# A change to a kernel

A Trainium2 kernel in raw Bass. Each change is traced through the code before it is run; then its result is given, and at the end why.

## The kernel

This version passes the check below. Parts that the changes do not touch are left out, as marked.

~~~python
from contextlib import ExitStack
import concourse.bass as bass
from concourse import mybir
ALU = mybir.AluOpType
ACT = mybir.ActivationFunctionType
AX = mybir.AxisListType
F32 = mybir.dt.float32
F16 = mybir.dt.float16
I32 = mybir.dt.int32
P = 128
HI, LO = 0, 1
PASSES = ((HI, HI), (LO, HI), (HI, LO))
SX = 8.0
SWB = 8.0
SH0 = SX * SWB
SW = 64.0
SWC = 32.0
SH1 = SX * SWC
SA = 512.0
LORA_SCALE = 2.0
EPS_TOPK = 1e-6
FAR = 1e30
def build_program(nc, cond_row, cond_er, xT, x, wc, mask, bias0, router, w0, wbase, bias1, lora_a, lora_b,
                  gate, w1, out):
    _, KT, N = xT.shape
    D = KT * P
    B = cond_er.shape[1]
    G = wc.shape[1]
    E = gate.shape[2]
    S = N // B
    NT = N // P
    TPB = S // P
    PAIRS = E // 2
    PW = 2 * D
    NEXP, WE = w1.shape[1:]
    FT = 3
    F = (WE - FT * D) // (2 * KT)
    FS = [min(P, F - P * f) for f in range(FT)]
    SHARED = NEXP - E
    FLAT = NEXP * WE
    NP = NT
    PIECE = FLAT // NP
    K_TOP = 2
# ... lines 44 to 50 stand in the diff
    with ExitStack() as ctx:
        def sb(name, shape, dt, where=ctx):
            return where.enter_context(nc.sbuf_tensor(name, shape, dt))
        def sem(name):
            return ctx.enter_context(nc.semaphore(name))
        def flat(ap):
            return ap.rearrange("p a b -> p (a b)")
        xs = sb("xs", [P, NT, 2, KT, P], F16)
        hs = sb("hs", [P, 2, KT, N], F16)
        x1 = sb("x1", [P, NT, D], F32)
        w1s = sb("w1s", [P, 2, FLAT], F16)
        wls = sb("wls", [P, B, 2, KT, D], F16)
# ... lines 63 to 65 left out
        ercol = sb("ercol", [P, B], F32)
        b_in = sb("b_in", [P, 2, KT], F32)
        b_sc = sb("b_sc", [P, 2, KT], F32)
        ident = sb("ident", [P, P], F32)
        ident16 = sb("ident16", [P, P], F16)
        before = sb("before", [P, P], F16)
        ones16 = sb("ones16", [P, P], F16)
        zrow = sb("zrow", [P, 2 * D], F16)
        rank_e = sb("rank_e", [P, E], F32)
# ... lines 75 to 80 stand in the diff
        coef = sb("coef", [P, NT, E], F32)
        sel16 = sb("sel16", [P, 2 * NT, E], F16)
        st = sb("st", [P, 9, NT], F32)
        M1, K1, M2, SUM, S2, REC, BIAS, W1, W2 = (st[:, i, :] for i in range(9))
# ... lines 85 to 87 left out
        idx = sb("idx", [P, 2, NT], I32)
# ... lines 89 to 91 left out
        exp_warm = sb("exp_warm", [1, 1], F32)
        l0 = ExitStack()
        w0s = sb("w0s", [P, 2, KT, E * D], F16, l0)
# ... lines 95 to 100 left out
        second = ExitStack()
        piece = sb("piece", [P, 2, PIECE], F32, second)
        la = sb("la", [P, D], F32, second)
        lb = sb("lb", [P, D], F32, second)
        lbw = sb("lbw", [P, 2, D], F32, second)
        wb_in = sb("wb_in", [P, KT * D], F32, second)
        wl = sb("wl", [P, 2, KT * D], F32, second)
# ... lines 108 to 111 left out
        acts = sb("acts", [P, 2, FT, 2, S], F16)
        rows = sb("rows", [P, 2, 2 * D], F16)
        rT = sb("rT", [P, 2, 2, KT, P], F16)
# ... lines 115 to 128 stand in the diff
                 "s_ra s_rx s_rg s_ru s_rsil s_rprod s_rhi s_rlo s_rc s_rcx s_rd s_ry s_cmb").split()
        sm = {n: sem(n) for n in names}
        s_wc = [sem(f"s_wc{c}") for c in range(4)]
        s_xin = [sem(f"s_xin{c}") for c in range(B)]
        s_w0in = [sem(f"s_w0in{c}") for c in range(PAIRS)]
# ... lines 134 to 140 stand in the diff
            o = e * WE + k * 2 * F + g * F + f * P
            return w1s[:, hl, o:o + FS[f]]
        def w_dn(hl, e, f):
            o = e * WE + KT * 2 * F + f * D
# ... lines 145 to 150 stand in the diff
            return not isinstance(i, int) or i >= 2
        def landed(i, par):
# ... lines 153 to 163 left out
        def _(sp):
# ... lines 165 to 195 left out
            def step(s, par):
                if known(s + 4):
                    sp.wait_ge(sm["s_ra"], s + 3)
                    load(s + 4, par)
                if known(s - 1):
                    sp.wait_ge(sm["s_ry"], s)
                    sp.dma_start(slot_out[bass.ds((s - 1) * P, P), :], yb[:, 1 - par]).then_inc(s_yst[1 - par], 16)
            sp.wait_ge(sm["s_scat"], 16 * K_TOP * NT)
# ... lines 204 to 214 stand in the diff
            def link(ins):
                done[0] += 1
                ins.then_inc(sm["s_pool"], 1)
                pool.wait_ge(sm["s_pool"], done[0])
# ... lines 219 to 242 left out
            for i in range(NP):
                pool.wait_ge(sm["s_pcsc"], i + 1)
                nc.gpsimd.tensor_tensor(w1s[:, LO, i * PIECE:(i + 1) * PIECE], piece[:, i % 2],
                                        w1s[:, HI, i * PIECE:(i + 1) * PIECE], ALU.subtract).then_inc(sm["s_pclo"], 1)
            pool.wait_ge(sm["s_zero"], 16)
            pool.wait_ge(sm["s_idx"], 1)
            pool.wait_ge(sm["s_rows"], NT)
            for t in range(NT):
                for k in range(K_TOP):
                    pool.indirect_dma_start(slot_rows, bass.IndirectOffsetOnAxis(idx[:, k, t:t + 1], 0),
                                            xs[:, t].rearrange("p a k n -> p (a k n)"), None).then_inc(sm["s_scat"], 16)
# ... lines 254 to 264 stand in the diff
                for o in range(KT):
                    i = layer * B * KT + c * KT + o
                    act.wait_ge(sm["s_h"], i + 1)
                    nc.scalar.activation(hs[:, HI, o, c * S:(c + 1) * S], bank[4 + i % 2][:], ACT.Identity,
                                         bias=b_sc[:, layer, o:o + 1]).then_inc(sm["s_hhi"], 1)
            def x_hi(c):
                act.wait_ge(s_xin[c], 16)
                nc.scalar.activation(chunk(c, HI), x_in[:, c % 2].rearrange("p k (t n) -> p k t n", n=P), ACT.Copy,
                                     scale=SX).then_inc(sm["s_xhi"], 1)
# ... lines 274 to 306 left out
            w0_hi(0)
            h_hi(0, 2)
# ... lines 309 to 359 stand in the diff
                act.wait_ge(sm["s_gu"], i + 1)
                if i >= 2:
# ... lines 362 to 373 stand in the diff
                    act.wait_ge(sm["s_rg"], i + 1)
                    if again(i):
                        act.wait_ge(sm["s_rprod"], i - 1)
                    nc.scalar.activation(sil[:, q, 0:F], bank[2 * q][:, 0:F], ACT.Silu,
                                         scale=1.0 / (SH1 * SW)).then_inc(sm["s_rsil"], 1)
# ... lines 379 to 381 left out
                    nc.scalar.activation(ract[:, q, HI], prod[:, q, 0:F], ACT.Copy).then_inc(sm["s_rhi"], 1)
                i = s - 1
                if known(i):
                    act.wait_ge(sm["s_rd"], i + 1)
# ... lines 386 to 395 stand in the diff
            done = [0]
            def link(ins):
                done[0] += 1
                ins.then_inc(sm["s_dve"], 1)
                dve.wait_ge(sm["s_dve"], done[0])
            def h_lo(layer, c):
                for o in range(KT):
                    i = layer * B * KT + c * KT + o
                    dve.wait_ge(sm["s_hhi"], i + 1)
                    nc.vector.scalar_tensor_tensor(hs[:, LO, o, c * S:(c + 1) * S], bank[4 + i % 2][:],
                                                   b_sc[:, layer, o:o + 1], hs[:, HI, o, c * S:(c + 1) * S],
                                                   ALU.add, ALU.subtract).then_inc(sm["s_hlo"], 1)
# ... lines 408 to 419 left out
            nc.vector.tensor_scalar(b_sc[:, 1], b_in[:, 1], SH1, None, ALU.mult).then_inc(sm["s_bsc"], 1)
# ... lines 421 to 438 left out
            nc.vector.scalar_tensor_tensor(rs[:, :, LO].rearrange("p a k e -> p a (k e)"),
                                           rin[:].rearrange("p a k e -> p a (k e)"), SW,
                                           rs[:, :, HI].rearrange("p a k e -> p a (k e)"),
                                           ALU.mult, ALU.subtract).then_inc(sm["s_rsp"], 1)
            masked(2)
            wb_lo(1)
            masked(3)
            h_lo(0, 0)
# ... lines 447 to 534 stand in the diff
                link(nc.vector.tensor_scalar(cnt[:], bank[6][:, NT * E:NT * E + E], float(P - 1), None, ALU.add))
                link(nc.vector.tensor_scalar(cnt[:], cnt[:], 7, None, ALU.arith_shift_right))
                link(nc.vector.tensor_copy(scan[:, 0, PAD:], cnt[:]))
                for i, d in enumerate((1, 2, 4)):
                    a, b = scan[:, i % 2], scan[:, (i + 1) % 2]
                    link(nc.vector.tensor_tensor(b[:, PAD:], a[:, PAD:], a[:, PAD - d:PAD - d + E], ALU.add))
                upto = scan[:, 1, PAD:]
                link(nc.vector.tensor_tensor(base[:], upto, cnt[:], ALU.subtract))
                link(nc.vector.scalar_tensor_tensor(t2[:], per_expert(base[:]), float(P), rank, ALU.mult, ALU.add))
                link(nc.vector.tensor_tensor(t1[:], oh1[:], t2[:], ALU.mult))
                link(nc.vector.tensor_reduce(W1, t1[:], AX.X, ALU.add))
# ... lines 546 to 551 stand in the diff
                link(nc.vector.tensor_scalar(tef[:], tef[:], float(E - 1), float(WE), ALU.min, ALU.mult))
                link(nc.vector.tensor_scalar(te[:], tef[:], float(SHARED * WE), None, ALU.add))
                for n, first_tile in enumerate((2, 3, 5, 6)):
# ... lines 555 to 563 stand in the diff
                dve.wait_ge(sm["s_sil"], i + 1)
                if i >= 2:
                    dve.wait_ge(sm["s_alo"], i - 1)
                    dve.wait_ge(sm["s_ahi"], i - 1)
                nc.vector.scalar_tensor_tensor(prod[0:M, i % 2], bank[2 * (i % 2) + 1][0:M],
                                               SA / (SH1 * SW), sil[0:M, i % 2], ALU.mult,
                                               ALU.mult).then_inc(sm["s_prod"], 1)
                dve.wait_ge(sm["s_ahi"], i + 1)
                nc.vector.tensor_tensor(acts[0:M, u % 2, f, LO], prod[0:M, i % 2], acts[0:M, u % 2, f, HI],
                                        ALU.subtract).then_inc(sm["s_alo"], 1)
            def accumulate(u):
                for q in range(TPB):
# ... lines 576 to 598 stand in the diff
                    dve.wait_ge(sm["s_rc"], i + 1)
                    if again(i):
# ... lines 601 to 607 left out
                if known(i):
# ... lines 609 to 611 left out
                    nc.vector.tensor_copy(rT[:, par].rearrange("p a k n -> p (a k n)").bitcast(F32),
                                          bank[4][:, 0:D]).then_inc(sm["s_rx"], 1)
                i = s + 1
                if known(i):
                    dve.wait_ge(sm["s_ru"], i + 1)
                    dve.wait_ge(sm["s_rsil"], i + 1)
                    nc.vector.scalar_tensor_tensor(prod[:, q, 0:F], bank[2 * q + 1][:, 0:F], SA / (SH1 * SW),
                                                   sil[:, q, 0:F], ALU.mult, ALU.mult).then_inc(sm["s_rprod"], 1)
# ... lines 620 to 635 stand in the diff
            def group(out_ap, terms, s=None):
                for i, (l, r) in enumerate(terms):
                    mm = nc.tensor.matmul(out_ap, l, r, start=(i == 0), stop=(i == len(terms) - 1))
                if s is not None:
                    mm.then_inc(sm[s], 1)
                return mm
            for g in range(G):
                if g % 2 == 0:
                    pe.wait_ge(s_wc[g // 2], 16)
                for b in range(2):
                    pe.wait_ge(sm["s_diag"], 2 * g + b + 1)
                    mm = nc.tensor.matmul(bank[6 + b][:], diag[:, b, g], wc_in[:, g], start=(g == 0), stop=(g == G - 1))
# ... lines 648 to 657 left out
            def logits(layer, c):
                pe.wait_ge(sm["s_hlo"], (layer * B + c + 1) * KT)
                for t in range(c * TPB, (c + 1) * TPB):
# ... lines 661 to 667 stand in the diff
                pe.wait_ge(sm["s_wblo"], c + 1)
                project(0, c)
                if c >= 1:
# ... lines 671 to 684 stand in the diff
                    if t >= c * TPB + 2:
                        pe.wait_ge(sm["s_rows"], t - 1)
                    for a in range(2):
                        for k in range(KT):
                            o = (a * KT + k) * P
                            mm = nc.tensor.transpose(bank16[4 + t % 2][:, o:o + P], hs[:, a, k, t * P:(t + 1) * P],
# ... lines 691 to 746 stand in the diff
                mm.then_inc(sm["s_gu"], 1)
            def ranks():
                pe.wait_ge(sm["s_sel"], 1)
                sel = sel16[:].rearrange("p t e -> p (t e)")
                nc.tensor.matmul(bank[6][:, 0:NT * E], before[:], sel[:, NT * E:], start=True, stop=False)
                for d in range(1, NT):
                    nc.tensor.matmul(bank[6][:, 0:NT * E], ones16[:], sel[:, (NT - d) * E:(2 * NT - d) * E],
                                     start=False, stop=(d == NT - 1))
                for t in range(NT, 2 * NT):
                    mm = nc.tensor.matmul(bank[6][:, NT * E:NT * E + E], ones16[:], sel[:, t * E:(t + 1) * E],
# ... lines 757 to 770 stand in the diff
                    skip_runtime_bounds_check_because="the table's entries are clamped where it is made")[1]
            def step(s, par, down_at, gate_at):
                q = 1 - par
                i = s + 2
                if known(i):
# ... lines 776 to 778 left out
                    for a in range(2):
                        for k in range(KT):
                            o = (a * KT + k) * P
                            mm = nc.tensor.transpose(bank16[4][:, o:o + P], rows[:, par, o:o + P], ident16[:])
# ... lines 783 to 792 left out
                if known(i):
                    pe.wait_ge(sm["s_rlo"], i + 1)
                    for f in range(FT):
                        for a in range(2):
                            o = (2 * f + a) * P
                            mm = nc.tensor.transpose(bank16[5][0:FS[f], o:o + P],
                                                     ract[:, par, a, f * P:f * P + FS[f]], ident16[:])
                    mm.then_inc(sm["s_rc"], 1)
                i = s + 2
                if known(i):
                    pe.wait_ge(sm["s_rx"], i + 1)
                    for g, done in enumerate(("s_rg", "s_ru")):
# ... lines 805 to 811 stand in the diff
                gate_at = experts(te[0:1, s + 2:s + 3])[0] if known(s + 2) else None
# ... lines 813 to 819 left out
            for s in range(3 + 2 * LOOPS, TILES + 1):
# ... lines 821 to 829 stand in the diff
           L1_cond_W_base, L1_cond_b_base, L1_cond_As, L1_cond_Bs, L1_ffn_gate_w, L1_ffn_exp_gate,
# ... lines 831 to 834 left out
    Bb, S, D = x.shape
    N, KT = Bb * S, D // P
    E, R, _ = L1_cond_As.shape
    F = L1_ffn_exp_gate.shape[2]
# ... lines 839 to 851 left out
    ins = {
        "cond_row": c(cond_8).reshape(1, -1),
        "cond_er": np.ascontiguousarray(np.repeat(c(cond_8).T, R, axis=0)),
        "xT": by_k(tok.T),
        "x": np.ascontiguousarray(tok.reshape(N // P, P, D).transpose(1, 0, 2)),
        "wc": np.ascontiguousarray(c(L0_cond_weight).reshape(E, D, KT, P).transpose(3, 0, 2, 1).reshape(P, E, KT * D)),
# ... lines 858 to 877 left out
~~~

## The check

Each version is built for the chip and then run in the instruction-level simulator with its race detector on. The run must end, and the outputs must be finite and agree with the reference within bounds. A version can fail by a data race, a semaphore race, a deadlock, NaN or inf, wrong values, a read of memory that it has not written, or a refusal by the build. The simulator fills memory that was never written with NaN and refuses most reads of bytes that still belong to an earlier tile.

## Change 1, to the kernel above

~~~diff
--- before.py
+++ after.py
@@ -44,7 +44,10 @@
     TILES = (N * K_TOP + E * (P - 1)) // P
     PAD = E // 2
     LOOPS = (TILES - 5) // 2
+    TWO = NT // 2
     UN = SHARED * B
+    EARLY = B + 1
+    YR = 8
     w1_flat = w1.rearrange("p e w -> p (e w)")
     slot_rows = nc.dram_tensor("slot_rows", (TILES * P, 2 * D), F16).ap()
     slot_out = nc.dram_tensor("slot_out", (TILES * P, D), F32).ap()
@@ -75,6 +78,7 @@
         tile_no = sb("tile_no", [1, TILES, E], F32)
         t1 = sb("t1", [P, NT, E], F32)
         t2 = sb("t2", [P, NT, E], F32)
+        lg = sb("lg", [P, NT, E], F32)
         ex = sb("ex", [P, NT, E], F32)
         oh1 = sb("oh1", [P, NT, E], F32)
         oh2 = sb("oh2", [P, NT, E], F32)
@@ -115,14 +119,14 @@
         ract = sb("ract", [P, 2, 2, F], F16)
         aT = sb("aT", [P, 2, FT, 2, P], F16)
         yb = sb("yb", [P, 2, D], F32)
-        yg = sb("yg", [P, 4, K_TOP, D], F32)
+        yg = sb("yg", [P, YR, K_TOP, D], F32)
         wc_in = x1[:].rearrange("p a b -> p (a b)").rearrange("p (g w) -> p g w", g=G)
         w0_in = [w1s[:, hl, FLAT - 2 * KT * PW:].bitcast(F32).rearrange("p (k w) -> p k w", k=KT) for hl in range(2)]
         diag_at = FLAT - 2 * KT * PW - 2 * 2 * G * P
         diag = w1s[:, HI, diag_at:diag_at + 2 * 2 * G * P].bitcast(F32).rearrange("p (b g m) -> p b g m", b=2, g=G)
         bank = [ctx.enter_context(nc.psum_tensor(f"bank{i}", [P, 512], F32)) for i in range(8)]
         bank16 = [b[:].bitcast(F16) for b in bank]
-        names = ("s_small s_mask s_xm s_bsc s_lbw s_lora s_wacc s_wbhi s_wblo s_xhi s_xsc s_xlo s_diag s_wbp "
+        names = ("s_lg s_small s_mask s_xm s_bsc s_lbw s_lora s_wacc s_wbhi s_wblo s_xhi s_xsc s_xlo s_diag s_wbp "
                  "s_h s_hhi s_hlo s_w0hi s_w0sc s_w0lo s_wlf s_wlhi s_wllo s_log s_dve s_pool s_exp s_exq s_r0 s_ffn "
                  "s_comb s_bias s_tr s_trhi s_trlo s_pchi s_pcsc s_pclo s_gu s_sil s_prod s_ahi s_alo s_dn s_acc "
                  "s_const s_rsp s_out s_lw s_zero s_rt s_rows s_sel s_rank s_idx s_scat s_w12 "
@@ -134,7 +138,7 @@
         s_piece = [sem(f"s_piece{c}") for c in range(NP)]
         s_row = [sem(f"s_row{c}") for c in range(2)]
         s_yst = [sem(f"s_yst{c}") for c in range(2)]
-        s_yg = [sem(f"s_yg{c}") for c in range(4)]
+        s_yg = [sem(f"s_yg{c}") for c in range(YR)]
         SMALL = 16 * 6
         block = ctx.enter_context(nc.Block())
         def w_gu(hl, e, k, g, f):
@@ -145,6 +149,10 @@
             return w1s[0:FS[f], hl, o:o + D]
         def chunk(c, hl):
             return xs[:, c * TPB:(c + 1) * TPB, hl].rearrange("p t k n -> p k t n")
+        def down_bank(u, q):
+            return bank[4 + (q if u >= 2 else q % 2)]
+        def turned():
+            return bank[6][:, 0:2 * D].rearrange("p (t k n) -> p t k n", t=2, k=KT)
         def known(i):
             return not isinstance(i, int) or 0 <= i < TILES
         def again(i):
@@ -204,11 +212,11 @@
             load(0, 0)
             load(1, 1)
             run_tiles(sp, step, 4)
-            for b in range(B):
-                sp.wait_ge(sm["s_acc"], (UN - B + b + 1) * TPB)
-                sp.wait_ge(sm["s_cmb"], (b + 1) * TPB * K_TOP)
-                sp.dma_start(out[:, b * TPB:(b + 1) * TPB], x1[:, b * TPB:(b + 1) * TPB]).then_inc(sm["s_out"], 16)
-            sp.wait_ge(sm["s_out"], 16 * B)
+            for t in range(0, NT, 2):
+                sp.wait_ge(sm["s_acc"], (UN - B) * TPB + t + 2)
+                sp.wait_ge(sm["s_cmb"], (t + 2) * K_TOP)
+                sp.dma_start(out[:, t:t + 2], x1[:, t:t + 2]).then_inc(sm["s_out"], 16)
+            sp.wait_ge(sm["s_out"], 16 * TWO)
         @block.gpsimd
         def _(pool):
             done = [0]
@@ -254,11 +262,11 @@
             pool.wait_ge(s_yst[0], 16 * ((TILES + 1) // 2))
             pool.wait_ge(s_yst[1], 16 * (TILES // 2))
             for t in range(NT):
-                if t >= 4:
-                    pool.wait_ge(sm["s_cmb"], (t - 3) * K_TOP)
+                if t >= YR:
+                    pool.wait_ge(sm["s_cmb"], (t - YR + 1) * K_TOP)
                 for k in range(K_TOP):
-                    pool.indirect_dma_start(yg[:, t % 4, k], None, slot_out,
-                                            bass.IndirectOffsetOnAxis(idx[:, k, t:t + 1], 0)).then_inc(s_yg[t % 4], 16)
+                    pool.indirect_dma_start(yg[:, t % YR, k], None, slot_out,
+                                            bass.IndirectOffsetOnAxis(idx[:, k, t:t + 1], 0)).then_inc(s_yg[t % YR], 16)
         @block.scalar
         def _(act):
             def h_hi(layer, c):
@@ -309,51 +317,53 @@
             w0_hi(1)
             h_hi(0, 3)
             nc.scalar.activation(exp_warm[:], ident[0:1, 0:1], ACT.Exp)
-            def exps(layer):
-                scale = 1.0 / (SH0 * SW) if layer == 0 else 1.0 / (SH1 * SW)
-                act.wait_ge(sm["s_exq"], layer + 1)
-                nc.scalar.activation(ex[:], ex[:], ACT.Exp, scale=scale).then_inc(sm["s_exp"], 1)
-            exps(0)
+            def exps(n, tiles, scale):
+                act.wait_ge(sm["s_exq"], n + 1)
+                nc.scalar.activation(ex[:, tiles], ex[:, tiles], ACT.Exp, scale=scale).then_inc(sm["s_exp"], 1)
+            exps(0, slice(0, NT // 2), 1.0 / (SH0 * SW))
             w0_hi(2)
             w0_hi(3)
             act.wait_ge(sm["s_xm"], 16)
             act.wait_ge(sm["s_r0"], 1)
             def add_bias(t):
                 nc.scalar.activation(x1[:, t], x1[:, t], ACT.Identity, bias=BIAS[:, t:t + 1]).then_inc(sm["s_bias"], 1)
-            def tr_hi(t):
-                act.wait_ge(sm["s_tr"], t + 1)
-                nc.scalar.activation(xs[:, t, HI], bank[6][:, 0:D].rearrange("p (k n) -> p k n", k=KT), ACT.Copy,
-                                     scale=SX).then_inc(sm["s_trhi"], 1)
+            def tr_hi(m):
+                act.wait_ge(sm["s_tr"], m + 1)
+                nc.scalar.activation(xs[:, 2 * m:2 * m + 2, HI], turned(), ACT.Copy, scale=SX).then_inc(sm["s_trhi"], 1)
             def copy_rows(c):
                 for t in range(c * TPB, (c + 1) * TPB):
                     act.wait_ge(sm["s_rt"], t + 1)
                     nc.scalar.activation(xs[:, t].rearrange("p a k n -> p (a k n)"), bank16[4 + t % 2][:, 0:2 * D],
                                          ACT.Copy).then_inc(sm["s_rows"], 1)
+            def split_piece(i):
+                act.wait_ge(s_piece[i], 16)
+                nc.scalar.activation(w1s[:, HI, i * PIECE:(i + 1) * PIECE], piece[:, i % 2], ACT.Copy,
+                                     scale=SW).then_inc(sm["s_pchi"], 1)
+                act.wait_ge(sm["s_pchi"], i + 1)
+                nc.scalar.activation(piece[:, i % 2], piece[:, i % 2], ACT.Copy, scale=SW).then_inc(sm["s_pcsc"], 1)
+            def wl_hi(b):
+                act.wait_ge(sm["s_wlf"], b + 1)
+                nc.scalar.activation(flat(wls[:, b, HI]), wl[:, b % 2], ACT.Copy).then_inc(sm["s_wlhi"], 1)
             add_bias(0)
             add_bias(1)
-            for t in range(NT):
-                if t + 2 < NT:
-                    add_bias(t + 2)
-                act.wait_ge(s_piece[t], 16)
-                nc.scalar.activation(w1s[:, HI, t * PIECE:(t + 1) * PIECE], piece[:, t % 2], ACT.Copy,
-                                     scale=SW).then_inc(sm["s_pchi"], 1)
-                act.wait_ge(sm["s_pchi"], t + 1)
-                nc.scalar.activation(piece[:, t % 2], piece[:, t % 2], ACT.Copy, scale=SW).then_inc(sm["s_pcsc"], 1)
-                if t >= 1:
-                    tr_hi(t - 1)
-                if 1 <= t <= B:
-                    b = t - 1
-                    act.wait_ge(sm["s_wlf"], b + 1)
-                    nc.scalar.activation(flat(wls[:, b, HI]), wl[:, b % 2], ACT.Copy).then_inc(sm["s_wlhi"], 1)
-                if t > TPB and t % TPB == 1:
-                    h_hi(1, t // TPB - 1)
-                if t > TPB and t % TPB == 3:
-                    copy_rows(t // TPB - 1)
-            tr_hi(NT - 1)
-            h_hi(1, B - 1)
-            nc.scalar.activation(exp_warm[:], ident[0:1, 0:1], ACT.Exp)
-            exps(1)
-            copy_rows(B - 1)
+            for m in range(TWO):
+                if m == 1:
+                    exps(1, slice(NT // 2, NT), 1.0 / (SH0 * SW))
+                if m == 3:
+                    act.wait_ge(sm["s_r0"], 2)
+                if m + 1 < TWO:
+                    add_bias(2 * m + 2)
+                    add_bias(2 * m + 3)
+                split_piece(2 * m)
+                if m >= 1:
+                    tr_hi(m - 1)
+                if m >= 3 and m % 2 == 1:
+                    copy_rows(m // 2 - 1)
+                if m < B:
+                    wl_hi(m)
+                split_piece(2 * m + 1)
+                if m >= 2 and m % 2 == 0:
+                    h_hi(1, m // 2 - 1)
             def shared_act(i):
                 u, f = i // FT, i % FT
                 M = FS[f]
@@ -362,12 +372,20 @@
                     act.wait_ge(sm["s_prod"], i - 1)
                 nc.scalar.activation(sil[0:M, i % 2], bank[2 * (i % 2)][0:M], ACT.Silu,
                                      scale=1.0 / (SH1 * SW)).then_inc(sm["s_sil"], 1)
+                if i == 1:
+                    tr_hi(TWO - 1)
+                if i == 2:
+                    h_hi(1, B - 1)
+                if i == 4:
+                    copy_rows(B - 1)
                 act.wait_ge(sm["s_prod"], i + 1)
                 if f == 0 and u >= 2:
                     act.wait_ge(sm["s_dn"], (u - 1) * TPB)
                 nc.scalar.activation(acts[0:M, u % 2, f, HI], prod[0:M, i % 2], ACT.Copy).then_inc(sm["s_ahi"], 1)
-            for i in range(B * FT):
+            for i in range(EARLY * FT):
                 shared_act(i)
+            nc.scalar.activation(exp_warm[:], ident[0:1, 0:1], ACT.Exp)
+            exps(2, slice(0, NT), 1.0 / (SH1 * SW))
             def step(s, par):
                 i, q = s + 1, 1 - par
                 if known(i):
@@ -386,10 +404,10 @@
                     if again(i):
                         act.wait_ge(s_yst[q], landed(i - 2, q))
                     nc.scalar.activation(yb[:, q], bank[6 + q][:, 0:D], ACT.Copy).then_inc(sm["s_ry"], 1)
-            act.wait_ge(sm["s_prod"], B * FT)
+            act.wait_ge(sm["s_prod"], EARLY * FT)
             run_tiles(act, step, 1)
             act.wait_ge(sm["s_rprod"], TILES)
-            for i in range(B * FT, UN * FT):
+            for i in range(EARLY * FT, UN * FT):
                 shared_act(i)
         @block.vector
         def _(dve):
@@ -447,88 +465,114 @@
             wb_lo(2)
             h_lo(0, 1)
             wb_lo(3)
-            h_lo(0, 2)
-            h_lo(0, 3)
-            def each(a):
-                return a.unsqueeze(2).to_broadcast([P, NT, E])
+            def each(a, tiles):
+                return a[:, tiles].unsqueeze(2).to_broadcast([P, tiles.stop - tiles.start, E])
             def per_expert(a):
                 return a.unsqueeze(1).to_broadcast([P, NT, E])
-            def top(src, best, onehot, after=None):
-                link(nc.vector.tensor_reduce(best, src, AX.X, ALU.max))
-                if after is not None:
-                    after()
-                link(nc.vector.tensor_tensor(t1[:], src, each(best), ALU.is_equal))
-                link(nc.vector.tensor_tensor(t1[:], t1[:], per_expert(rank_e[:]), ALU.mult))
-                link(nc.vector.tensor_reduce(K1, t1[:], AX.X, ALU.max))
-                link(nc.vector.tensor_tensor(onehot[:], t1[:], each(K1), ALU.is_equal))
-            def route(layer):
-                lg = bank[6 + layer][:, 0:NT * E].rearrange("p (t e) -> p t e", t=NT)
-                dve.wait_ge(sm["s_log"], layer + 1)
-                if layer == 0:
-                    dve.wait_ge(sm["s_const"], 1)
-                top(lg, M1, oh1, lambda: nc.vector.tensor_tensor(ex[:], lg, each(M1), ALU.subtract)
-                    .then_inc(sm["s_exq"], 1))
-                link(nc.vector.scalar_tensor_tensor(t2[:], oh1[:], -FAR, lg, ALU.mult, ALU.add))
-                top(t2[:], M2, oh2)
+            def top(src, best, onehot, tiles):
+                h = tiles.stop - tiles.start
+                link(nc.vector.tensor_reduce(best[:, tiles], src, AX.X, ALU.max))
+                link(nc.vector.tensor_tensor(t1[:, tiles], src, each(best, tiles), ALU.is_equal))
+                link(nc.vector.tensor_tensor(t1[:, tiles], t1[:, tiles],
+                                             rank_e[:].unsqueeze(1).to_broadcast([P, h, E]), ALU.mult))
+                link(nc.vector.tensor_reduce(K1[:, tiles], t1[:, tiles], AX.X, ALU.max))
+                link(nc.vector.tensor_tensor(onehot[:, tiles], t1[:, tiles], each(K1, tiles), ALU.is_equal))
+            def largest(tiles):
+                top(lg[:, tiles], M1, oh1, tiles)
+                nc.vector.tensor_tensor(ex[:, tiles], lg[:, tiles], each(M1, tiles), ALU.subtract).then_inc(sm["s_exq"], 1)
+            def second(tiles):
+                link(nc.vector.scalar_tensor_tensor(t2[:, tiles], oh1[:, tiles], -FAR, lg[:, tiles], ALU.mult, ALU.add))
+                top(t2[:, tiles], M2, oh2, tiles)
+                link(nc.vector.tensor_tensor(t1[:, tiles], oh1[:, tiles], oh2[:, tiles], ALU.add))
+            def shares0(half, tiles):
+                dve.wait_ge(sm["s_exp"], half + 1)
+                link(nc.vector.tensor_tensor(t1[:, tiles], ex[:, tiles], t1[:, tiles], ALU.mult))
+                link(nc.vector.tensor_reduce(S2[:, tiles], t1[:, tiles], AX.X, ALU.add))
+                link(nc.vector.tensor_reduce(SUM[:, tiles], ex[:, tiles], AX.X, ALU.add))
+                link(nc.vector.scalar_tensor_tensor(S2[:, tiles], SUM[:, tiles], EPS_TOPK, S2[:, tiles], ALU.mult, ALU.add))
+                link(nc.vector.reciprocal(REC[:, tiles], S2[:, tiles]))
+                link(nc.vector.tensor_scalar(REC[:, tiles], REC[:, tiles], 1.0 / (SH0 * SW), None, ALU.mult))
+                link(nc.vector.tensor_tensor(coef[:, tiles], t1[:, tiles], each(REC, tiles), ALU.mult))
+                link(nc.vector.tensor_tensor(t1[:, tiles], t1[:, tiles], coef[:, tiles], ALU.mult))
+                link(nc.vector.tensor_reduce(S2[:, tiles], t1[:, tiles], AX.X, ALU.add))
+                link(nc.vector.reciprocal(SUM[:, tiles], SUM[:, tiles]))
+                nc.vector.scalar_tensor_tensor(BIAS[:, tiles], S2[:, tiles], SH0 * SW, SUM[:, tiles], ALU.mult,
+                                               ALU.mult).then_inc(sm["s_r0"], 1)
+            def take_logits(layer, half, tiles):
+                dve.wait_ge(sm["s_log"], 4 if layer else half + 1)
+                at = bank[6 + layer][:, tiles.start * E:tiles.stop * E].rearrange("p (t e) -> p t e", e=E)
+                ins = nc.vector.tensor_copy(lg[:, tiles], at)
+                ins.then_inc(sm["s_lg"], 1)
+                dve.wait_ge(sm["s_lg"], 2 * layer + half + 1)
+            HALVES = [slice(0, NT // 2), slice(NT // 2, NT)]
+            ALL = slice(0, NT)
+            dve.wait_ge(sm["s_const"], 1)
+            take_logits(0, 0, HALVES[0])
+            h_lo(0, 2)
+            largest(HALVES[0])
+            h_lo(0, 3)
+            second(HALVES[0])
+            take_logits(0, 1, HALVES[1])
+            shares0(0, HALVES[0])
+            def tr_lo(m):
+                dve.wait_ge(sm["s_trhi"], m + 1)
+                nc.vector.scalar_tensor_tensor(xs[:, 2 * m:2 * m + 2, LO], turned(), SX, xs[:, 2 * m:2 * m + 2, HI],
+                                               ALU.mult, ALU.subtract).then_inc(sm["s_trlo"], 1)
+            def lora_scaled(b):
+                if b >= 2:
+                    dve.wait_ge(sm["s_lora"], b - 1)
+                nc.vector.tensor_scalar(lbw[:, b % 2], lb[:], ercol[:, b:b + 1], LORA_SCALE * SWC, ALU.mult,
+                                        ALU.mult).then_inc(sm["s_lbw"], 1)
+            dve.wait_ge(sm["s_lw"], 48)
+            lora_scaled(0)
+            for m in range(TWO):
+                if m < B:
+                    dve.wait_ge(sm["s_lora"], m + 1)
+                    if m >= 2:
+                        dve.wait_ge(sm["s_wllo"], m - 1)
+                    nc.vector.scalar_tensor_tensor(wl[:, m % 2], wb_in[:], SWC, bank[7][:], ALU.mult,
+                                                   ALU.add).then_inc(sm["s_wlf"], 1)
+                    if m + 1 < B:
+                        lora_scaled(m + 1)
+                dve.wait_ge(sm["s_bias"], 2 * m + 2)
+                for j in range(PAIRS):
+                    n = 2 * (m * PAIRS + j)
+                    for h in range(2):
+                        e = 2 * j + h
+                        for a in range(2):
+                            t = 2 * m + a
+                            if h == 0:
+                                dve.wait_ge(sm["s_ffn"], n + a + 1)
+                            if e:
+                                dve.wait_ge(sm["s_comb"], 2 * n + 2 * h + a - 1)
+                            nc.vector.scalar_tensor_tensor(x1[:, t], bank[(n + a) % 4][:, h * D:(h + 1) * D],
+                                                           coef[:, t, e:e + 1], x1[:, t], ALU.mult,
+                                                           ALU.add).then_inc(sm["s_comb"], 1)
+                if m >= 1:
+                    tr_lo(m - 1)
+                if m < B:
+                    dve.wait_ge(sm["s_wlhi"], m + 1)
+                    nc.vector.tensor_tensor(flat(wls[:, m, LO]), wl[:, m % 2], flat(wls[:, m, HI]),
+                                            ALU.subtract).then_inc(sm["s_wllo"], 1)
+                if m == 0:
+                    largest(HALVES[1])
+                if m == 1:
+                    second(HALVES[1])
+                if m == 2:
+                    shares0(1, HALVES[1])
+                if m >= 2 and m % 2 == 0:
+                    h_lo(1, m // 2 - 1)
+            def shares1():
+                dve.wait_ge(sm["s_exp"], 3)
                 link(nc.vector.tensor_tensor(t1[:], oh1[:], oh2[:], ALU.add))
-                if layer == 1:
-                    nc.vector.tensor_copy(sel16[:, NT:], t1[:]).then_inc(sm["s_sel"], 1)
-                dve.wait_ge(sm["s_exp"], layer + 1)
                 link(nc.vector.tensor_tensor(t1[:], ex[:], t1[:], ALU.mult))
                 link(nc.vector.tensor_reduce(S2, t1[:], AX.X, ALU.add))
-                if layer == 0:
-                    link(nc.vector.tensor_reduce(SUM, ex[:], AX.X, ALU.add))
-                    link(nc.vector.scalar_tensor_tensor(S2, SUM, EPS_TOPK, S2, ALU.mult, ALU.add))
-                    link(nc.vector.reciprocal(REC, S2))
-                    link(nc.vector.tensor_tensor(coef[:], t1[:], each(REC), ALU.mult))
-                    link(nc.vector.tensor_tensor(t1[:], t1[:], coef[:], ALU.mult))
-                    link(nc.vector.tensor_reduce(S2, t1[:], AX.X, ALU.add))
-                    link(nc.vector.reciprocal(SUM, SUM))
-                    nc.vector.tensor_tensor(BIAS, S2, SUM, ALU.mult).then_inc(sm["s_r0"], 1)
-                    link(nc.vector.tensor_scalar(coef[:], coef[:], 1.0 / (SH0 * SW), None, ALU.mult))
-                else:
-                    link(nc.vector.reciprocal(REC, S2))
-                    link(nc.vector.tensor_scalar(REC, REC, 1.0 / (SA * SW), None, ALU.mult))
-                    link(nc.vector.tensor_tensor(coef[:], t1[:], each(REC), ALU.mult))
-            route(0)
-            def tr_lo(t):
-                dve.wait_ge(sm["s_trhi"], t + 1)
-                nc.vector.scalar_tensor_tensor(xs[:, t, LO], bank[6][:, 0:D].rearrange("p (k n) -> p k n", k=KT),
-                                               SX, xs[:, t, HI], ALU.mult, ALU.subtract).then_inc(sm["s_trlo"], 1)
-            for t in range(NT):
-                if t < B:
-                    if t == 0:
-                        dve.wait_ge(sm["s_lw"], 48)
-                    if t >= 2:
-                        dve.wait_ge(sm["s_lora"], t - 1)
-                    nc.vector.tensor_scalar(lbw[:, t % 2], lb[:], ercol[:, t:t + 1], LORA_SCALE * SWC, ALU.mult,
-                                            ALU.mult).then_inc(sm["s_lbw"], 1)
-                dve.wait_ge(sm["s_bias"], t + 1)
-                for j in range(PAIRS):
-                    dve.wait_ge(sm["s_ffn"], t * PAIRS + j + 1)
-                    for h in range(2):
-                        e = 2 * j + h
-                        if e:
-                            dve.wait_ge(sm["s_comb"], t * E + e)
-                        nc.vector.scalar_tensor_tensor(x1[:, t], bank[j][:, h * D:(h + 1) * D], coef[:, t, e:e + 1],
-                                                       x1[:, t], ALU.mult, ALU.add).then_inc(sm["s_comb"], 1)
-                if t >= 1:
-                    tr_lo(t - 1)
-                if 1 <= t <= B:
-                    b = t - 1
-                    dve.wait_ge(sm["s_lora"], b + 1)
-                    if b >= 2:
-                        dve.wait_ge(sm["s_wllo"], b - 1)
-                    nc.vector.scalar_tensor_tensor(wl[:, b % 2], wb_in[:], SWC, bank[7][:], ALU.mult,
-                                                   ALU.add).then_inc(sm["s_wlf"], 1)
-                    dve.wait_ge(sm["s_wlhi"], b + 1)
-                    nc.vector.tensor_tensor(flat(wls[:, b, LO]), wl[:, b % 2], flat(wls[:, b, HI]),
-                                            ALU.subtract).then_inc(sm["s_wllo"], 1)
-                if t > TPB and t % TPB == 1:
-                    h_lo(1, t // TPB - 1)
-            tr_lo(NT - 1)
-            h_lo(1, B - 1)
-            route(1)
+                link(nc.vector.reciprocal(REC, S2))
+                link(nc.vector.tensor_scalar(REC, REC, 1.0 / (SA * SW), None, ALU.mult))
+                link(nc.vector.tensor_tensor(coef[:], t1[:], each(REC, ALL), ALU.mult))
+                for k, (oh, w) in enumerate(((oh1, W1), (oh2, W2))):
+                    link(nc.vector.tensor_tensor(t1[:], oh[:], coef[:], ALU.mult))
+                    link(nc.vector.tensor_reduce(w, t1[:], AX.X, ALU.add))
             def slots():
                 rank = bank[6][:, 0:NT * E].rearrange("p (t e) -> p t e", t=NT)
                 dve.wait_ge(sm["s_rank"], 1)
@@ -546,6 +590,7 @@
                 link(nc.vector.tensor_tensor(t1[:], oh2[:], t2[:], ALU.mult))
                 link(nc.vector.tensor_reduce(W2, t1[:], AX.X, ALU.add))
                 nc.vector.tensor_copy(idx[:], st[:, 7:9]).then_inc(sm["s_idx"], 1)
+            def tile_experts():
                 link(nc.vector.tensor_tensor(tile_no[:], tile_no[:],
                                              scan[0:1, 1, PAD:].unsqueeze(1).to_broadcast([1, TILES, E]), ALU.is_ge))
                 link(nc.vector.tensor_reduce(tef[:], tile_no[:], AX.X, ALU.add))
@@ -555,9 +600,6 @@
                     tiles = te[:, first_tile:first_tile + 2 * LOOPS - 1:2]
                     ins = nc.vector.tensor_copy(te4[:, :, n], tiles)
                 ins.then_inc(sm["s_idx"], 1)
-                for k, (oh, w) in enumerate(((oh1, W1), (oh2, W2))):
-                    link(nc.vector.tensor_tensor(t1[:], oh[:], coef[:], ALU.mult))
-                    link(nc.vector.tensor_reduce(w, t1[:], AX.X, ALU.add))
             def shared_dve(i):
                 u, f = i // FT, i % FT
                 M = FS[f]
@@ -576,23 +618,35 @@
                     i = u * TPB + q
                     t = (u % B) * TPB + q
                     dve.wait_ge(sm["s_dn"], i + 1)
-                    nc.vector.scalar_tensor_tensor(x1[:, t], bank[4 + i % 2][:, 0:D], 1.0 / (SA * SW), x1[:, t],
+                    nc.vector.scalar_tensor_tensor(x1[:, t], down_bank(u, q)[:, 0:D], 1.0 / (SA * SW), x1[:, t],
                                                    ALU.mult, ALU.add).then_inc(sm["s_acc"], 1)
-            def combine(c):
-                for t in range(c * TPB, (c + 1) * TPB):
-                    dve.wait_ge(s_yg[t % 4], 16 * K_TOP * (t // 4 + 1))
+            def combine(tiles):
+                for t in tiles:
+                    dve.wait_ge(s_yg[t % YR], 16 * K_TOP * (t // YR + 1))
                     for k, w in enumerate((W1, W2)):
                         if k:
                             dve.wait_ge(sm["s_cmb"], t * K_TOP + k)
-                        nc.vector.scalar_tensor_tensor(x1[:, t], yg[:, t % 4, k], w[:, t:t + 1], x1[:, t],
+                        nc.vector.scalar_tensor_tensor(x1[:, t], yg[:, t % YR, k], w[:, t:t + 1], x1[:, t],
                                                        ALU.mult, ALU.add).then_inc(sm["s_cmb"], 1)
-            for i in range(B * FT):
+            for i in range(EARLY * FT):
                 shared_dve(i)
+                if i == 0:
+                    tr_lo(TWO - 1)
                 if i == 1:
-                    slots()
+                    h_lo(1, B - 1)
+                if i == 2:
+                    take_logits(1, 0, ALL)
+                    largest(ALL)
+                if i == 3:
+                    second(ALL)
+                    nc.vector.tensor_copy(sel16[:, NT:], t1[:]).then_inc(sm["s_sel"], 1)
                 if i >= FT and i % FT == 1:
                     accumulate(i // FT - 1)
-            accumulate(B - 1)
+                if i == 4:
+                    slots()
+                if i == 5:
+                    tile_experts()
+            accumulate(EARLY - 1)
             def step(s, par):
                 i, q = s - 1, 1 - par
                 if known(i):
@@ -620,16 +674,17 @@
                     dve.wait_ge(sm["s_rhi"], i + 1)
                     nc.vector.tensor_tensor(ract[:, q, LO], prod[:, q, 0:F], ract[:, q, HI],
                                             ALU.subtract).then_inc(sm["s_rlo"], 1)
-            dve.wait_ge(sm["s_ahi"], B * FT)
+            dve.wait_ge(sm["s_ahi"], EARLY * FT)
             run_tiles(dve, step, 2)
-            for i in range(B * FT, UN * FT):
+            shares1()
+            for i in range(EARLY * FT, UN * FT):
                 shared_dve(i)
-                if i % FT == 1:
-                    u = i // FT - 1
-                    if u >= B:
-                        accumulate(u)
-                        combine(u % B)
-            combine(B - 1)
+                u = i // FT - 1
+                if i % FT == 1 and u >= EARLY:
+                    accumulate(u)
+                if i > EARLY * FT:
+                    n = i - EARLY * FT - 1
+                    combine(range(2 * n, min(2 * n + 2, NT)))
             accumulate(UN - 1)
         @block.tensor
         def _(pe):
@@ -661,7 +716,7 @@
                     mm = group(bank[6 + layer][:, t * E:(t + 1) * E],
                                [(hs[:, a, k, t * P:(t + 1) * P], rs[:, layer, b, k, :])
                                 for k in range(KT) for a, b in PASSES])
-                if c == B - 1:
+                if c % 2 == 1:
                     mm.then_inc(sm["s_log"], 1)
             for c in range(B):
                 pe.wait_ge(sm["s_xlo"], c + 1)
@@ -671,14 +726,20 @@
                     if c == 1:
                         pe.wait_ge(sm["s_rsp"], 2)
                         pe.wait_ge(sm["s_wacc"], 3)
+                    if c == 3:
+                        pe.wait_ge(sm["s_lg"], 1)
                     logits(0, c - 1)
             logits(0, B - 1)
-            def transposes(t):
-                pe.wait_ge(sm["s_comb"], (t + 1) * E)
-                if t >= 1:
-                    pe.wait_ge(sm["s_trlo"], t)
-                for k in range(KT):
-                    mm = nc.tensor.transpose(bank[6][:, k * P:(k + 1) * P], x1[:, t, k * P:(k + 1) * P], ident[:])
+            def transposes(m):
+                pe.wait_ge(sm["s_comb"], (m + 1) * 2 * E)
+                if m == 0:
+                    pe.wait_ge(sm["s_lg"], 2)
+                else:
+                    pe.wait_ge(sm["s_trlo"], m)
+                for a in range(2):
+                    for k in range(KT):
+                        o = (a * KT + k) * P
+                        mm = nc.tensor.transpose(bank[6][:, o:o + P], x1[:, 2 * m + a, k * P:(k + 1) * P], ident[:])
                 mm.then_inc(sm["s_tr"], 1)
             def token_rows(c):
                 for t in range(c * TPB, (c + 1) * TPB):
@@ -691,56 +752,60 @@
                                                      ident16[:])
                     mm.then_inc(sm["s_rt"], 1)
             def layer1_input(c):
-                pe.wait_ge(sm["s_trlo"], (c + 1) * TPB)
+                pe.wait_ge(sm["s_trlo"], (c + 1) * TPB // 2)
                 pe.wait_ge(sm["s_wllo"], c + 1)
                 if c >= 1:
                     pe.wait_ge(sm["s_rows"], c * TPB)
                 project(1, c)
-            for t in range(NT):
-                for j in range(PAIRS):
-                    if t == 0:
-                        pe.wait_ge(sm["s_w0lo"], j + 1)
-                    else:
-                        pe.wait_ge(sm["s_comb"], (t - 1) * E + 2 * j + 2)
-                    group(bank[j][:], [(hs[:, a, k, t * P:(t + 1) * P], w0s[:, b, k, j * PW:(j + 1) * PW])
-                                       for k in range(KT) for a, b in PASSES], "s_ffn")
-                if t >= 1:
-                    transposes(t - 1)
-                if 1 <= t <= B:
-                    b = t - 1
-                    pe.wait_ge(sm["s_lbw"], b + 1)
-                    if b >= 1:
-                        pe.wait_ge(sm["s_wlf"], b)
+            for m in range(TWO):
+                if m < B:
+                    pe.wait_ge(sm["s_lbw"], m + 1)
+                    if m >= 1:
+                        pe.wait_ge(sm["s_wlf"], m)
                     for k in range(KT):
-                        mm = nc.tensor.matmul(bank[7][:, k * D:(k + 1) * D], la[:, k * P:(k + 1) * P], lbw[:, b % 2],
+                        mm = nc.tensor.matmul(bank[7][:, k * D:(k + 1) * D], la[:, k * P:(k + 1) * P], lbw[:, m % 2],
                                               start=True, stop=True)
                     mm.then_inc(sm["s_lora"], 1)
-                if t > TPB:
-                    c = t // TPB - 1
-                    if t % TPB == 1:
-                        layer1_input(c)
-                    if t % TPB == 2:
-                        logits(1, c)
-                    if t % TPB == 3:
-                        token_rows(c)
-            transposes(NT - 1)
-            layer1_input(B - 1)
-            logits(1, B - 1)
-            token_rows(B - 1)
+                for j in range(PAIRS):
+                    if m == 0:
+                        pe.wait_ge(sm["s_w0lo"], j + 1)
+                    for a in range(2):
+                        n = 2 * (m * PAIRS + j) + a
+                        if n >= 4:
+                            pe.wait_ge(sm["s_comb"], 2 * (n - a - 4) + 3 + a)
+                        t = 2 * m + a
+                        group(bank[n % 4][:], [(hs[:, x, k, t * P:(t + 1) * P], w0s[:, y, k, j * PW:(j + 1) * PW])
+                                               for k in range(KT) for x, y in PASSES], "s_ffn")
+                    if j == 1 and m >= 1:
+                        transposes(m - 1)
+                    if j == 2 and m >= 3 and m % 2 == 1:
+                        if m == 3:
+                            pe.wait_ge(sm["s_wlf"], B)
+                        logits(1, m // 2 - 1)
+                        token_rows(m // 2 - 1)
+                if m >= 2 and m % 2 == 0:
+                    layer1_input(m // 2 - 1)
             def down(u):
                 e = u // B
                 pe.wait_ge(sm["s_alo"], (u + 1) * FT)
                 for q in range(TPB):
                     i = u * TPB + q
-                    if i >= 2:
-                        pe.wait_ge(sm["s_acc"], i - 1)
-                    group(bank[4 + i % 2][:, 0:D], [(acts[0:FS[f], u % 2, f, a, q * P:(q + 1) * P], w_dn(b, e, f))
+                    if u < 2:
+                        if i >= 2:
+                            pe.wait_ge(sm["s_acc"], i - 1)
+                    elif u == 2:
+                        pe.wait_ge(sm["s_acc"], min(i - 1, 2 * TPB))
+                    else:
+                        pe.wait_ge(sm["s_acc"], i + 1 - TPB)
+                    group(down_bank(u, q)[:, 0:D], [(acts[0:FS[f], u % 2, f, a, q * P:(q + 1) * P], w_dn(b, e, f))
                                                     for f in range(FT) for a, b in PASSES], "s_dn")
             def gate_up(i):
                 u, f = i // FT, i % FT
                 c, e = u % B, u // B
                 if i >= 2:
                     pe.wait_ge(sm["s_prod"], i - 1)
+                else:
+                    pe.wait_ge(sm["s_comb"], NT * E - 4 + 4 * i)
                 for g in range(2):
                     mm = group(bank[2 * (i % 2) + g][0:FS[f]], [(w_gu(a, e, k, g, f), hs[:, b, k, c * S:(c + 1) * S])
                                                                for k in range(KT) for a, b in PASSES])
@@ -757,14 +822,23 @@
                                           start=(t == NT), stop=(t == 2 * NT - 1))
                 mm.then_inc(sm["s_rank"], 1)
             pe.wait_ge(sm["s_pclo"], NP)
-            pe.wait_ge(sm["s_rows"], NT)
-            for i in range(B * FT):
+            for i in range(EARLY * FT):
                 gate_up(i)
+                if i == 0:
+                    transposes(TWO - 1)
                 if i == 1:
+                    layer1_input(B - 1)
+                if i == 2:
+                    logits(1, B - 1)
+                if i == 3:
+                    token_rows(B - 1)
+                if i >= FT and i % FT == 1:
+                    if i == FT + 1:
+                        pe.wait_ge(sm["s_rows"], NT)
+                    down(i // FT - 1)
+                if i == 4:
                     ranks()
-                if i >= FT and i % FT == 1:
-                    down(i // FT - 1)
-            down(B - 1)
+            down(EARLY - 1)
             def experts(ap):
                 return nc.values_load_multi_w_load_instructions(
                     ap, engines=(nc.tensor.engine,), min_val=SHARED * WE, max_val=(NEXP - 1) * WE,
@@ -805,7 +879,7 @@
                         group(bank[2 * par + g][:, 0:F],
                               [(rT[:, par, a, k], w1s[:, b, bass.ds(gate_at + (k * 2 + g) * F, F)])
                                for k in range(KT) for a, b in PASSES], done)
-            pe.wait_ge(sm["s_acc"], B * TPB)
+            pe.wait_ge(sm["s_acc"], EARLY * TPB)
             pe.wait_ge(sm["s_idx"], 2)
             def single(s, par):
                 down_at = experts(te[0:1, s - 1:s])[0] if known(s - 1) else None
@@ -821,9 +895,9 @@
                 single(s, s % 2)
             pe.wait_ge(sm["s_rcx"], TILES)
             pe.wait_ge(sm["s_rprod"], TILES)
-            for i in range(B * FT, UN * FT):
+            for i in range(EARLY * FT, UN * FT):
                 gate_up(i)
-                if i % FT == 1 and i // FT - 1 >= B:
+                if i % FT == 1 and i // FT - 1 >= EARLY:
                     down(i // FT - 1)
             down(UN - 1)
 def kernel(x, cond_8, L0_cond_weight, L0_cond_mask, L0_cond_bias, L0_ffn_router_w, L0_ffn_expert_weights,
~~~

### Trace

1. Hunks in order.
 - Constants: TWO, EARLY = B+1 and YR = 8 are added.
 - Buffers: `lg` is added and `yg` grows to 8 slots. `down_bank` uses banks 4–7 from u = 2. `turned` views bank 6. Semaphores `s_lg` and 8 `s_yg` are added.
 - SP: the output goes out in pairs of tiles.
 - Pool: the gather ring is taken modulo YR.
 - ACT: `exps` is split in three, the main loop runs over pairs m, and the tail of `tr_hi`, `h_hi` and `copy_rows` moves inside `shared_act` at i = 1, 2, 4.
 - DVE: routing works by halves, layer 0 runs in pairs, `tile_experts` and `shares1` are split off, and `combine` is interleaved two tiles at a time.
 - PE: `s_log` is raised twice per layer, layer 0 rotates over banks 0–3, and the tail of `transposes`, `layer1_input`, `logits` and `token_rows` moves into the early shared loop at i = 0, 1, 2, 3.

2. Sizes. The scan shifts (1, 2, 4) with PAD = E//2 fit E = 8, so PAIRS = 4. `h_hi(0, 3)` as the last chunk gives B = 4. The old `t % TPB == 3` and the new pairing (`copy_rows(m // 2 - 1)`, two tiles per m, two m per chunk) give TPB = 4, NT = 16, TWO = 8. Bank 7 holds KT*D = 512 columns, so KT = 2 and D = 256. EARLY = 5, FT = 3.

3. Layer 0 logits in halves. `if c % 2 == 1: mm.then_inc(sm["s_log"], 1)` gives 1 and 2 for layer 0, 3 and 4 for layer 1. `take_logits(0, 0)` waits for 1, and PE waits `s_lg` 1 before `logits(0, 2)` writes bank 6 again. Layer 1 waits for 4 and reads bank 7. `transposes(0)` waits `s_lg` 2 before taking bank 6. These values agree.

4. Do the rotating banks free in time? The group for n = 4 (a = 0) waits `2 * (n - a - 4) + 3 + a` = 3. Combine indices for pair n = 0 run h0a0, h0a1, h1a0, h1a1, so the last read of bank 0 is the third. For n = 5 the wait is 4, the fourth. At the end, `gate_up(0)` waits 124: pair n = 60 in banks 0 and 1 ends at combine 124. `gate_up(1)` waits 128. In DVE, `2 * n + 2 * h + a - 1` is the count covering the previous update of the same x1 tile, two instructions back. Correct.

5. Scaling: REC now carries 1/(SH0*SW), and BIAS multiplies S2 back by SH0*SW; the values are unchanged. `add_bias(8)` comes in m = 3 after `act.wait_ge(sm["s_r0"], 2)`, raised by `shares0(1, ...)` at DVE m = 2, which needs `exps(1)` from ACT m = 1, which needs `largest(HALVES[1])` at DVE m = 0. No cycle.

6. Lora and bank 7: in m = 3 PE waits `s_wlf` B before `logits(1, 0)`. DVE raises the fourth at the start of m = 3, after the lora matmul PE issued at its own start of m = 3. Fine.

7. `copy_rows` within the main loop: ACT runs it for chunks 0, 1, 2 at m = 3, 5, 7, so `s_rows` stands at 12 when the loop ends. PE issues `token_rows` for 0, 1, 2 at those same m, after j = 2. ACT reaches each `copy_rows` behind `tr_hi(m - 1)`, whose transposes PE issued at j = 1, earlier in its stream. No cycle there.

8. Question: does the tail, moved into the early loop, still let each engine reach what the other waits for? PE order: gate_up(0), transposes(7), gate_up(1), layer1_input(3), gate_up(2), logits(1, 3), gate_up(3), token_rows(3), gate_up(4). ACT order: shared_act(0); shared_act(1) with tr_hi(7); shared_act(2) with h_hi(1, 3); shared_act(3); shared_act(4) with copy_rows(3).
 - gate_up(1) needs only combines. ACT then passes `s_gu` 2 and does `tr_hi(7)`. DVE does `tr_lo(7)` after shared_dve(0).
 - layer1_input(3) needs `s_trlo` 8, `s_wllo` 4 and `s_rows` 12: all reachable.
 - gate_up(2) needs `s_prod` 1, so ACT passes `s_gu` 3 and does `h_hi(1, 3)`; DVE's `h_lo(1, 3)` follows. logits(1, 3) can run.
 - gate_up(3) needs `s_prod` 2: reached. `s_gu` is now 4.

9. token_rows(3) runs t = 12 to 15 and has `if t >= c * TPB + 2: pe.wait_ge(sm["s_rows"], t - 1)`. With c = 3, t = 12 writes bank 4 and t = 13 writes bank 5 without that wait. At t = 14 PE waits for `s_rows` ≥ 13, and the count is 12.

10. Who raises it to 13? Only `copy_rows(3)`, for t = 12. It now sits in `shared_act` under `if i == 4`, which comes after that call's first line `act.wait_ge(sm["s_gu"], i + 1)`, hence `s_gu` ≥ 5. The fifth increment is the last matmul of gate_up(4) (`mm.then_inc(sm["s_gu"], 1)` stands after the g loop, once per call). gate_up(4) is behind token_rows(3) in PE's stream.

11. Can anything break the ring? PE executes its waits in program order and no other engine raises `s_gu`; no other printed line raises `s_rows`. ACT also waits in program order, so it cannot hoist `copy_rows(3)`. In the old code `copy_rows(B - 1)` stood before any shared_act, so the wait at t = 14 could be met. Here PE waits for ACT and ACT waits for PE, on every schedule.

12. Downstream places, briefly. `down(2)` writes banks 6 and 7 after `s_acc` 8; accumulate(1) stands after `slots` and `take_logits(1, ...)` on DVE, so the rank data has been read.
 The `yg` ring: t = 8 waits `s_cmb` 2, covering tile 0. SP's output at t waits `s_acc` 16+t+2 and `s_cmb` 2(t+2): consistent.

13. One weaker place: at i = 19 DVE runs accumulate(5) on tiles 4–7 and then combine on 6 and 7. The first combine of tile 6 waits only for `s_yg`, with one instruction after the accumulate of tile 6 and no semaphore covering it. The Trainium skill's VectorE page says the pipeline drain alone does not make a same-engine read-after-write safe, though one intervening op removed the fault measured there. A possible finding, but later than step 11.

14. Weighing: the ring of step 11 is certain and met before routed work begins; step 13 is only possible and never reached. The forecast is a deadlock, with PE at `s_rows` ≥ 13 and ACT at `s_gu` ≥ 5, and DVE, Pool and SP starving behind them.

Verdict before the run: it deadlocks (chance of passing: 3 in 100).

### Result

The version deadlocked.

~~~text
DeadlockException: Deadlock detected!
simulate(): machine quiescent with 40 timeline(s) still parked — deadlock:
  core 0 I-111: parked on SemWait { wait: SyncWait { sync_type: semaphore, id: 156, ant_name: Some("s_scat"), wait_mode: sem_ge_imm, wait_value: Some(512), wait_reg: None }, receive_overhead_ns: 0 }
  core 0 I-1534: parked on SemWait { wait: SyncWait { sync_type: semaphore, id: 140, ant_name: Some("s_sil"), wait_mode: sem_ge_imm, wait_value: Some(5), wait_reg: None }, receive_overhead_ns: 11 }
  core 0 I-282: parked on SemWait { wait: SyncWait { sync_type: semaphore, id: 155, ant_name: Some("s_idx"), wait_mode: sem_ge_imm, wait_value: Some(1), wait_reg: None }, receive_overhead_ns: 8 }
  core 0 I-2941: parked on SemWait { wait: SyncWait { sync_type: semaphore, id: 152, ant_name: Some("s_rows"), wait_mode: sem_ge_imm, wait_value: Some(13), wait_reg: None }, receive_overhead_ns: 29 }
~~~

## Trying a fix

Step 11 names this ring: `s_rows` 13 is PE in `token_rows(3)`; `s_sil` 5 is DVE starved in `shared_dve(4)`, `s_idx` 1 Pool, `s_scat` 512 SP. The cut list shows no `s_gu` line. `copy_rows(3)` must precede that wait. Step 13's uncovered `x1` update also needs a wait.

~~~diff
--- before.py
+++ after.py
@@ -377,5 +377,5 @@
                 if i == 2:
                     h_hi(1, B - 1)
-                if i == 4:
+                if i == 3:
                     copy_rows(B - 1)
                 act.wait_ge(sm["s_prod"], i + 1)
@@ -683,7 +683,9 @@
                 if i % FT == 1 and u >= EARLY:
                     accumulate(u)
+                    dve.wait_ge(sm["s_acc"], (u + 1) * TPB)
                 if i > EARLY * FT:
                     n = i - EARLY * FT - 1
                     combine(range(2 * n, min(2 * n + 2, NT)))
+            dve.wait_ge(sm["s_cmb"], NT * K_TOP)
             accumulate(UN - 1)
         @block.tensor
~~~

At i = 3 ACT needs only `s_gu` 4, raised before `token_rows(3)`, so `s_rows` reaches 16. The `s_acc` wait covers tile 6; the `s_cmb` wait covers tile 15, whose last combine stands four instructions before its last accumulate while `down(7)` waits only for older accumulates. Both counts are raised earlier on DVE, so neither can block. The remaining risk is a second fault in the late stages, which the deadlock kept from running. Chance of passing: 77 in 100.

The patched version passed the check.

The pass confirms the cure by `if i == 3`; the patched version was not run on a chip. The `x1` waits were not tested alone, so no run shows that step 13's update needs one. At u = 6 the `s_acc` wait is not needed: the combines after it take tiles 12 to 15, not 8 to 11. That `UN` is 8 rests on input shapes that are not printed. Corrections: "must precede": its copy at t = 14 awaits `s_rt` 15, raised after PE's wait. "needs only": also `s_prod` and `s_rt`. "waits only": `down(7)` also awaits `s_alo` 24, raised before that combine.

## Why change 1 failed

The rule comes from the code: each queue meets its waits in program order, so a wait can be met only by work that its producer reaches without it. In the earlier kernel `copy_rows(B - 1)` preceded every `shared_act`, and PE waited for `s_rows` NT before its first `gate_up`.

A chip would be harmed too: the Trainium skill's page on debugging hangs lists unsatisfiable semaphore waits as a cause of hangs.

The trace in hindsight. The forecast was right, and steps 9 to 11 decided it. One slip does not bear on the verdict: step 1 says that 8 `s_yg` are added, but the list grows from 4 to 8. The message's 512 = 16·2·16 confirms NT = 16 from step 2. Step 14's ACT wait is not printed; it follows from the code and `s_sil` 5.

Step 13 named a possible second fault, unreached in the failing run, so whether the checker would report it is not shown. It left out `accumulate(UN - 1)`, which in the failing version directly follows the combine of tiles 14 and 15 with only `s_dn` waits. The patched version has a wait at both places, so its pass does not settle the question.

To carry over. When work is moved within a queue, check that no wait can be met only by work that comes after that wait, whether by queue order or through the waits of other queues.
